# A change to a kernel

A Trainium2 kernel in raw Bass for eight cores. Each change is traced through the code before it is run; then its result is given, and at the end why.

## The inputs

From the reference program:

~~~python
kernel_name = 'mk_seq_preln_d2_jaxref_r8_fe4e90'
~~~

The reference program's inputs, by name, type and shape, before any split over the cores:

~~~text
L0_attn_hidden_states: float32 [4, 512, 256]
L0_attn_Wq: float32 [256, 2048]
L0_attn_Wk: float32 [256, 2048]
L0_attn_Wv: float32 [256, 2048]
L0_attn_conv_q: float32 [2048, 4]
L0_attn_conv_k: float32 [2048, 4]
L0_attn_conv_v: float32 [2048, 4]
L0_attn_Wf1: float32 [256, 128]
L0_attn_Wf2: float32 [128, 128]
L0_attn_Wb: float32 [256, 16]
L0_attn_A_log: float32 [16]
L0_attn_dt_bias: float32 [128]
L0_attn_Wg: float32 [256, 2048]
L0_attn_bg: float32 [2048]
L0_attn_norm_w: float32 [128]
L0_attn_Wo: float32 [2048, 256]
L0_ffn_router_w: float32 [256, 8]
L0_ffn_gate_w: float32 [8, 256, 256]
L0_ffn_up_w: float32 [8, 256, 256]
L0_ffn_down_w: float32 [8, 256, 256]
L0_ffn_shared_gate_w: float32 [256, 256]
L0_ffn_shared_up_w: float32 [256, 256]
L0_ffn_shared_down_w: float32 [256, 256]
L1_attn_Wq: float32 [256, 256]
L1_attn_bq: float32 [256]
L1_attn_Wk: float32 [256, 256]
L1_attn_bk: float32 [256]
L1_attn_Wv: float32 [256, 256]
L1_attn_bv: float32 [256]
L1_attn_Wo: float32 [256, 256]
L1_attn_bo: float32 [256]
L1_attn_slopes: float32 [16]
L1_ffn_positions: int32 [2, 128]
L1_ffn_ln1_w: float32 [256]
L1_ffn_ln2_w: float32 [256]
L1_ffn_q_w: float32 [3072, 256]
L1_ffn_kv_w: float32 [4160, 256]
L1_ffn_o_w: float32 [256, 2048]
L1_ffn_gate_w: float32 [16, 256]
L1_ffn_w1: float32 [16, 352, 256]
L1_ffn_w2: float32 [16, 256, 176]
L1_ffn_sh_gu_w: float32 [704, 256]
L1_ffn_sh_down_w: float32 [256, 352]
~~~

## The kernel

This version passes the check below. Parts that the changes do not touch are left out, as marked.

~~~python
from contextlib import ExitStack
import numpy as np
from concourse import mybir
P = 128
F32 = mybir.dt.float32
BF16 = mybir.dt.bfloat16
I32 = mybir.dt.int32
ALU = mybir.AluOpType
ACT = mybir.ActivationFunctionType
AX_X = mybir.AxisListType.X
B, T, D = 4, 512, 256
CORES = 8
PAIR = CORES // B
TPB = T // P
KC = D // P
# ... lines 16 to 18 left out
H = 16
BANK = 512
DH = 128
NG = 8
TAPS = 4
LEVELS = 7
HALF = P // 2
SMALL = 5
NEAR = 1 << SMALL
NEARS = P // NEAR
SLOTS = 4
GROUPS = H // SLOTS
CELLS = SLOTS * TPB
WIDE = SLOTS * T
# ... lines 33 to 40 left out
    def sb(name, shape, dt=F32):
        return ctx.enter_context(nc.sbuf_tensor(name, shape, dt))
    def ps(name, shape):
        return ctx.enter_context(nc.psum_tensor(name, shape, F32))
    def sem(name):
        return ctx.enter_context(nc.semaphore(name))
# ... lines 47 to 51 left out
        sb, ps, sem = pools(nc, ctx)
# ... lines 53 to 64 left out
def norm_block(nc, tag, X, XT, ident, eps, rms_weight=None, kept=None, rows_out=None, rms_eps=None,
# ... lines 66 to 68 left out
    with ExitStack() as ctx:
        sb, ps, sem = pools(nc, ctx)
# ... lines 71 to 82 left out
        bank = [ps(f"{tag}bank{t}", [P, KC, P]) for t in range(tiles)]
# ... lines 84 to 90 left out
        w_loaded = sem(tag + "w_loaded")
# ... lines 92 to 94 left out
        def _(sp):
            if rms:
                sp.dma_start(weight[:, :], rms_weight).then_inc(w_loaded, 16)
# ... lines 98 to 100 left out
        def _(dve):
# ... lines 102 to 133 left out
            if rms:
                dve.wait_ge(w_loaded, 16)
# ... lines 136 to 169 left out
class DecayWeights:
    LOADS = 5
    def __init__(self, nc, ctx, w):
        sb, ps, sem = pools(nc, ctx)
# ... lines 174 to 180 left out
    def load(self, eng):
# ... lines 182 to 185 left out
        eng.dma_start(self.dtb[:, :], w["L0_attn_dt_bias"].unsqueeze(1)).then_inc(self.loaded, 16)
        eng.dma_start(self.alog[:, :], w["L0_attn_A_log"].unsqueeze(1).broadcast_to([H, NG]).unsqueeze(2)
                      ).then_inc(self.loaded, 16)
class DeltaWeights:
    CONSTS = 4
    def __init__(self, nc, ctx, w, consts):
        sb, ps, sem = pools(nc, ctx)
# ... lines 193 to 197 left out
        self.near_eye = sb("near_eye", [P, NEAR])
        self.const_loaded = sem("const_loaded")
        self.w_loaded = sem("a_w_loaded")
        self.g_loaded = sem("g_loaded")
        self.w, self.consts = w, consts
    def load_vkq(self, eng, grp):
        for k, nm in enumerate(("Wv", "Wk", "Wq")):
            src = self.w["L0_attn_" + nm].rearrange("(c p) n -> p c n", p=P)
            eng.dma_start(self.W[:, k, :, :], src[:, :, group_columns(grp)]).then_inc(self.w_loaded, 16)
    def load_gate(self, eng, grp):
        src = self.w["L0_attn_Wg"].rearrange("(c p) n -> p c n", p=P)
        eng.dma_start(self.W[:, 3, :, :], src[:, :, group_columns(grp)]).then_inc(self.g_loaded, 16)
        eng.dma_start(self.bg[:, :], self.w["L0_attn_bg"].rearrange("(a n) -> a n", a=1)[:, group_columns(grp)]
                      .broadcast_to([P, SLOTS * DH])).then_inc(self.g_loaded, 16)
    def load_first(self, eng):
# ... lines 213 to 215 left out
        eng.dma_start(self.near_eye[:, :], self.consts["near_eye"]).then_inc(self.const_loaded, 16)
        eng.dma_start(self.nw[:, :], self.w["L0_attn_norm_w"].unsqueeze(1)).then_inc(self.const_loaded, 16)
# ... lines 218 to 220 left out
class Units:
# ... lines 222 to 225 left out
    def tile(self, x):
        return self.tiles[self.place[x] % len(self.tiles)]
    def free(self, x):
        n = self.place[x] - len(self.tiles)
        return self.taken[n] if n >= 0 else (self.written, 0)
    def full(self, x):
        return self.written, self.place[x] + 1
def delta_block(nc, X, XT, beta, ident, decay_dram, w, dw, gw):
    PRE = 3 * SLOTS
    NL = LEVELS + 2
    LOWER, UPPER = slice(0, HALF), slice(HALF, P)
    EIGHT = CELLS // 2
    with ExitStack() as ctx:
        sb, ps, sem = pools(nc, ctx)
        W, cw, nw, bg = gw.W, gw.cw, gw.nw, gw.bg
        mask, near_eye = gw.mask, gw.near_eye
        wo = sb("wo", [P, SLOTS, D])
        vkq = [sb(nm, [P, WIDE]) for nm in ("VT", "KT", "QT")]
        VT, KT, QT = vkq
        gate = sb("gate", [P, CELLS, DH])
        bv = sb("bv", [P, CELLS, DH])
# ... lines 247 to 254 stand in the diff
        Ysb = sb("Ysb", [P, CELLS, NEAR])
        B5 = sb("B5", [P, CELLS, NEAR])
        BY = sb("BY", [P, CELLS, HALF])
        Tm = sb("Tm", [P, CELLS, HALF])
        R = sb("R", [P, CELLS, P])
        Aqk = sb("Aqk", [P, CELLS, P])
        S = [sb(f"S{j}", [P, SLOTS, DH]) for j in range(2)]
# ... lines 262 to 271 left out
        brk = sb("brk", [P, CELLS])
# ... lines 273 to 283 left out
        bankY = ps("bankY", [P, BANK])
        bankD = ps("bankD", [P, BANK])
        bankT = ps("bankT", [P, BANK])
        bankZ = ps("bankZ", [P, BANK])
        P_written, Q_written, Y_written = sem("P_written"), sem("Q_written"), sem("Y_written")
        D_written, T_written, Z_written = sem("D_written"), sem("T_written"), sem("Z_written")
        const_loaded, w_loaded, g_loaded = gw.const_loaded, gw.w_loaded, gw.g_loaded
# ... lines 291 to 303 left out
        const_set, zero_set = sem("const_set"), sem("zero_set")
# ... lines 305 to 308 left out
        silu_done = sem("silu_done")
        gate_added, gate_done = sem("gate_added"), sem("gate_done")
        squared = sem("squared")
# ... lines 312 to 322 stand in the diff
        ysq_ready = sem("ysq_ready")
        yms_ready = sem("yms_ready")
        yms_step = sem("yms_step")
# ... lines 326 to 331 left out
        def p_units():
# ... lines 333 to 337 left out
            for g in range(GROUPS):
                more = g < GROUPS - 1
# ... lines 340 to 364 left out
        def y_units():
            order = []
            for g in range(GROUPS):
                order += [(("gate", g, b), (gate_added, TPB * g + b + 1)) for b in range(1, TPB, 2)]
                order += [(("a", g, l), (y_ready, (SMALL + 1) * g + l + 1)) for l in range(SMALL + 1)]
                order += [(("far", g, h), (far_y_ready, 2 * g + h + 1)) for h in range(2)]
                order += [(("y", g, c), (R1_ready, (TPB - 1) * g + c)) for c in range(1, TPB)]
            return order
        def d_units():
# ... lines 374 to 380 stand in the diff
        def t_units():
# ... lines 382 to 388 stand in the diff
            return order
        def z_units():
            def turn(g, c):
# ... lines 392 to 399 left out
        PU = Units(bankP, P_written, p_units())
        QU = Units(bankQ, Q_written, q_units())
        YU = Units([bankY], Y_written, y_units())
        DU = Units([bankD], D_written, d_units())
        TU = Units([bankT], T_written, t_units())
# ... lines 405 to 412 left out
        def upper(ap, s):
            return ap.rearrange("p i (n two s) -> p i n two s", two=2, s=s)[:, :, :, 1, :]
        def lower(ap, s):
            return ap.rearrange("p i (n two s) -> p i n two s", two=2, s=s)[:, :, :, 0, :]
        def flat(ap):
            return ap.rearrange("p a b -> p (a b)")
        def near(j):
            return slice(NEAR * j, NEAR * (j + 1))
        def cells(bank, n):
            return bank.rearrange("p (i n) -> p i n", n=n)
# ... lines 423 to 436 left out
        def _(sp):
# ... lines 438 to 444 left out
            def body(grp, more):
                def load_decay(k):
# ... lines 447 to 449 left out
                    elif grp and k == 0:
                        sp.wait_ge(*PU.full(("kt", grp - 1, SLOTS - 1)))
# ... lines 452 to 459 left out
                sp.wait_ge(*PU.full(("proj", grp, PRE - 1)))
                if more:
                    gw.load_vkq(sp, grp + 1)
                if grp:
                    sp.wait_ge(*PU.full(("out", grp - 1, TPB - 1)))
# ... lines 465 to 474 left out
        def _(pool):
# ... lines 476 to 485 left out
            for k in range(LEVELS):
# ... lines 487 to 494 left out
                then(nc.gpsimd.tensor_tensor(sv[:, :, 0, :], sv[:, :, 0, :],
                                             pv[:, :, 1, s - 1:s].broadcast_to([P, nb, s]), ALU.mult))
                then(nc.gpsimd.tensor_tensor(pv[:, :, 1, :], pv[:, :, 1, :],
                                             pv[:, :, 0, s - 1:s].broadcast_to([P, nb, s]), ALU.mult))
            nc.gpsimd.sem_inc(lev_ready, 1)
            def scale(k, grp):
                d = dec[:, k % 2, :]
                pool.wait_ge(dec_loaded[k % 2], loads_of(grp, k))
# ... lines 503 to 514 stand in the diff
                else:
                    nc.gpsimd.tensor_tensor(d, KT[:, :], d, ALU.mult).then_inc(scaled, 1)
            def norms(which, grp):
                pool.wait_ge(squared, 2 * SLOTS * grp + SLOTS * (which + 1))
                v = slice(which * CELLS, (which + 1) * CELLS)
                then(nc.gpsimd.tensor_scalar(ss[:, v], sq[:, v], 1e-6, None, ALU.add))
                then(nc.gpsimd.tensor_tensor(rr[:, v], ss[:, v], mhalf[:, :], ALU.pow))
                if which == 0:
                    bt = flat(beta[:, SLOTS * grp:SLOTS * (grp + 1), :])
                    if grp == 0:
                        pool.wait_ge(d_act, 5)
                    then(nc.gpsimd.tensor_tensor(brk[:, :], rr[:, v], bt, ALU.mult))
                    nc.gpsimd.tensor_tensor(cc[:, :], brk[:, :], rr[:, v], ALU.mult).then_inc(norm_ready, 1)
                else:
                    then(nc.gpsimd.tensor_scalar(rq[:, :], rr[:, v], float(DH) ** -0.5, None, ALU.mult))
                    then(nc.gpsimd.tensor_scalar(rq2[:, :], rq[:, :], 1.0 / DH, None, ALU.mult))
                    nc.gpsimd.tensor_tensor(rq2[:, :], rq2[:, :], rq[:, :], ALU.mult).then_inc(norm_ready, 1)
            def scale_y(c, grp):
# ... lines 533 to 538 left out
                nc.gpsimd.tensor_tensor(y1[c % 2][:, :, :], y1[c % 2][:, :, :],
                                        yscale[:, c, :].unsqueeze(2).broadcast_to([P, SLOTS, DH]),
                                        ALU.mult).then_inc(y_scaled, 1)
# ... lines 542 to 552 stand in the diff
                for k in (*range(4, LEVELS), LEVELS + 1, LEVELS):
                    scale(k, grp)
                pool.wait_ge(norm_ready, 2 * (grp + 1))
                for c in range(TPB):
                    scale_y(c, grp)
                    if more and c >= TPB - 2:
# ... lines 559 to 562 left out
        def _(act):
            act.wait_ge(const_loaded, 16 * gw.CONSTS)
            def tap(n, g):
                k, b = divmod(n, SLOTS)
                x = ("proj", g, n)
                act.wait_ge(*PU.full(x))
                nc.scalar.activation(vkq[k][:, b * T:(b + 1) * T], PU.tile(x)[:, :], ACT.Copy,
                                     scale=cw[:, k, SLOTS * g + b, TAPS - 1:TAPS]).then_inc(tap_done, 1)
            def silu(n, g):
                k, b = divmod(n, SLOTS)
                act.wait_ge(conv_step, (TAPS - 1) * (PRE * g + n + 1))
                v = vkq[k][:, b * T:(b + 1) * T]
                nc.scalar.activation(v, v, ACT.Silu).then_inc(silu_done, 1)
            act.wait_ge(d_f_mm, 1)
            nc.scalar.activation(FT, acc_f[:, :], ACT.Copy).then_inc(d_f_sb, 1)
            act.wait_ge(dw.loaded, 16 * dw.LOADS)
            nc.scalar.activation(rate[:, :], dw.alog[:, :], ACT.Exp).then_inc(rate_ready, 1)
            act.wait_ge(w_loaded, 48)
# ... lines 581 to 599 left out
            act.wait_ge(zero_set, 4)
            def take_y(grp, c):
                x = ("turn", grp, c)
                act.wait_ge(*ZU.full(x))
                if c >= 2:
                    act.wait_ge(*PU.full(("out", grp, c - 2)))
                nc.scalar.activation(flat(yT[c % 2][:, :, :]), bankZ[:, :], ACT.Copy,
                                     scale=nw[:, 0:1]).then_inc(yT_ready, 1)
            def body(grp, more):
                def squares(m):
                    units = norm_units(m)
                    x = ("norm", grp, m)
                    act.wait_ge(*units.full(x))
                    for i in range(4):
                        v = units.tile(x)[:, i * P:(i + 1) * P]
                        last = nc.scalar.activation(v, v, ACT.Square, accum_out=sq[:, 4 * m + i:4 * m + i + 1])
                    last.then_inc(squared, 1)
                def silu_gates(b):
# ... lines 618 to 623 stand in the diff
                    i = slice(EIGHT * h, EIGHT * (h + 1))
                    bank = QU.tile(x)[:, :].rearrange("p (i w n) -> p w i n", i=EIGHT, w=2)
                    nc.scalar.activation(B5[:, i, :], bank[:, 0], ACT.Copy)
                    nc.scalar.activation(Aqk[near(0), i, near(1)], bank[near(0), 1], ACT.Copy)
                    nc.scalar.activation(Aqk[near(2), i, near(3)], bank[near(2), 1], ACT.Copy
                                         ).then_inc(near_pairs_ready, 1)
                def take_far(b):
                    x = ("far", grp, b)
                    act.wait_ge(*QU.full(x))
                    i = slice(TPB * b, TPB * (b + 1))
                    bank = QU.tile(x)[LOWER, :].rearrange("p (i w n) -> p w i n", i=TPB, w=2)
                    nc.scalar.activation(BY[LOWER, i, :], bank[:, 0], ACT.Copy)
                    nc.scalar.activation(Aqk[LOWER, i, UPPER], bank[:, 1], ACT.Copy).then_inc(far_pairs_ready, 1)
                if grp:
                    tap(PRE - 1, grp)
                    silu(PRE - 1, grp)
                for m in range(2 * SLOTS):
                    squares(m)
                    if grp and m == 0:
# ... lines 643 to 656 stand in the diff
                last.then_inc(aqk_spread, 1)
                take_far(0)
                act.wait_ge(T_ready, SMALL * (grp + 1))
# ... lines 660 to 669 stand in the diff
                act.wait_ge(*TU.full(("join", grp)))
                for j in (0, 2):
                    last = nc.scalar.activation(R[near(j), :, near(j + 1)], cells(bankT[near(j), :], NEAR), ACT.Copy,
# ... lines 673 to 678 left out
                for h in range(2):
                    act.wait_ge(*TU.full(("far", grp, h)))
                    nc.scalar.activation(R[LOWER, EIGHT * h:EIGHT * (h + 1), UPPER], cells(bankT[LOWER, :], HALF),
                                         ACT.Copy, scale=-1.0).then_inc(r_whole, 1)
                for b in range(SLOTS):
                    x = ("kt", grp, b)
                    act.wait_ge(*PU.full(x))
                    nc.scalar.activation(flat(ktm[:, 4 * b:4 * b + 4, :]), PU.tile(x)[:, :], ACT.Copy
                                         ).then_inc(ktm_ready, 1)
                for c in range(TPB):
# ... lines 689 to 691 left out
                    act.wait_ge(*TU.full(("u", grp, c)))
# ... lines 693 to 718 left out
        def _(pe):
            def mm(out, lhsT, rhs, first=True, last=True):
                return nc.tensor.matmul(out, lhsT, rhs, start=first, stop=last)
            def project(n, g):
                k, b = divmod(n, SLOTS)
                x = ("proj", g, n)
                pe.wait_ge(*PU.free(x))
                for c in range(KC):
                    last = mm(PU.tile(x)[:, :], W[:, k, c, b * DH:(b + 1) * DH], XT[:, c, :], c == 0, c == KC - 1)
                last.then_inc(P_written, 1)
            def y_turn(grp, c):
                pe.wait_ge(*ZU.free(("turn", grp, c)))
# ... lines 731 to 734 left out
            def y_out(grp, c):
                x = ("out", grp, c)
                pe.wait_ge(yT_ready, TPB * grp + c + 1)
                pe.wait_ge(*PU.free(x))
# ... lines 739 to 745 left out
            pe.wait_ge(w_loaded, 48)
            project(0, 0)
            pe.wait_ge(d_f_sb, 1)
            mm(acc_g[:, :], dw.wf2[:, :], FT).then_inc(d_g_mm, 1)
# ... lines 750 to 756 left out
            pe.wait_ge(zero_set, 4)
            pe.wait_ge(const_loaded, 16 * gw.CONSTS)
            pe.wait_ge(d_act, 5)
            def body(grp, more):
                def gates(b):
                    units = gate_units(b)
                    x = ("gate", grp, b)
                    pe.wait_ge(*units.free(x))
# ... lines 765 to 767 left out
                def norm(m):
# ... lines 769 to 772 left out
                    pe.wait_ge(*units.free(x))
# ... lines 774 to 778 left out
                def turn_values(b):
                    x = ("vt", grp, b)
                    pe.wait_ge(*PU.free(x))
                    for i in range(4):
                        t = 4 * b + i
                        last = nc.tensor.transpose(PU.tile(x)[:, i * P:(i + 1) * P], VT[:, t * P:(t + 1) * P],
                                                   ident[:, :])
                    last.then_inc(P_written, 1)
                def tokens(t, j):
                    return slice(t * P + NEAR * j, t * P + NEAR * (j + 1))
                def diagonal():
                    x = ("diag", grp)
                    pe.wait_ge(silu_done, PRE * (grp + 1))
                    pe.wait_ge(*QU.free(x))
# ... lines 793 to 797 left out
                def pairs(l):
# ... lines 799 to 802 left out
                    pe.wait_ge(*QU.free(x))
# ... lines 804 to 810 left out
                def near_pairs(h):
                    x = ("near", grp, h)
                    pe.wait_ge(scaled, NL * grp + SMALL + 1)
                    pe.wait_ge(q_scaled, LEVELS * grp + SMALL + 1)
                    pe.wait_ge(*QU.free(x))
                    for i in range(EIGHT):
                        t = EIGHT * h + i
                        for rows_ in (LOWER, UPPER):
                            of = t * P + rows_.start
# ... lines 820 to 823 left out
                def far_pairs(b):
# ... lines 825 to 827 left out
                    pe.wait_ge(*QU.free(x))
                    for i in range(TPB):
                        of = (TPB * b + i) * P
                        out = QU.tile(x)[LOWER, i * P:(i + 1) * P]
                        last = mm(out.rearrange("p (w n) -> p w n", w=2), KQ[0][:, 0, of:of + HALF],
                                  KQ[0][:, :, of + HALF:of + P])
# ... lines 834 to 864 stand in the diff
                    pe.wait_ge(*YU.free(("a", grp, SMALL)))
                    for t in range(CELLS):
                        for j in (0, 2):
                            last = mm(bankY[near(j + 1), t * NEAR:(t + 1) * NEAR], B5[near(j), t, :], Tc[near(j), t, :])
                    last.then_inc(Y_written, 1)
                def join_b():
                    pe.wait_ge(y_ready, (SMALL + 1) * (grp + 1))
                    pe.wait_ge(R_ready, SMALL * (grp + 1))
                    pe.wait_ge(*DU.free(("join", grp)))
# ... lines 874 to 876 left out
                    pe.wait_ge(*TU.free(("join", grp)))
# ... lines 878 to 881 left out
                    last.then_inc(T_written, 1)
                def far_a(h):
                    pe.wait_ge(far_pairs_ready, SLOTS * grp + 2 * (h + 1))
                    pe.wait_ge(tm_spread, grp + 1)
                    pe.wait_ge(tm_joined, grp + 1)
                    pe.wait_ge(*YU.free(("far", grp, h)))
                    for i in range(EIGHT):
                        t = EIGHT * h + i
                        last = mm(bankY[UPPER, i * HALF:(i + 1) * HALF], BY[LOWER, t, :], Tm[LOWER, t, :])
# ... lines 891 to 897 stand in the diff
                        t = EIGHT * h + i
                        last = mm(bankT[LOWER, i * HALF:(i + 1) * HALF], BY[UPPER, t, :], R[UPPER, t, UPPER])
                    last.then_inc(T_written, 1)
                def turn_keys(b):
                    x = ("kt", grp, b)
                    pe.wait_ge(scaled, NL * grp + LEVELS + 1)
                    pe.wait_ge(*PU.free(x))
# ... lines 905 to 925 left out
                norm(4)
                norm(5)
                diagonal()
# ... lines 929 to 944 stand in the diff
                        near_pairs(0)
                        near_pairs(1)
# ... lines 947 to 952 stand in the diff
                far_a(0)
                far_a(1)
                far_b(0)
# ... lines 956 to 959 left out
                for c in range(TPB):
# ... lines 961 to 963 left out
                    if c:
                        pe.wait_ge(S_ready, (TPB - 1) * grp + c)
                        pe.wait_ge(*YU.free(("y", grp, c)))
# ... lines 967 to 977 left out
                    else:
                        pe.wait_ge(bv_ready, SLOTS * (grp + 1))
                    pe.wait_ge(*TU.free(("u", grp, c)))
# ... lines 981 to 983 left out
                    last.then_inc(T_written, 1)
# ... lines 985 to 987 left out
                    if c < TPB - 1:
                        x = ("s", grp, c)
                        pe.wait_ge(*QU.free(x))
# ... lines 991 to 994 left out
                    pe.wait_ge(*DU.free(("o", grp, c)))
                    if c == 0:
                        pe.wait_ge(aqk_spread, grp + 1)
# ... lines 998 to 1013 left out
            y_out(GROUPS - 1, TPB - 2)
            y_turn(GROUPS - 1, TPB - 1)
            y_out(GROUPS - 1, TPB - 1)
# ... lines 1017 to 1024 stand in the diff
            dve.wait_ge(const_loaded, 16 * gw.CONSTS)
            def conv_tap(n, g, j):
                k, b = divmod(n, SLOTS)
# ... lines 1028 to 1036 left out
            def conv(n, g):
                for j in range(1, TAPS):
                    conv_tap(n, g, j)
            def add_out(grp, c):
                x = ("out", grp, c)
                dve.wait_ge(*PU.full(x))
                nc.vector.tensor_tensor(X[:, c, :], PU.tile(x)[:, 0:D], X[:, c, :], ALU.add).then_inc(added, 1)
            def mean_squares(grp, c):
                dve.wait_ge(ysq_ready, SLOTS * (TPB * grp + c + 1))
                dve.wait_ge(norm_ready, 2 * (grp + 1))
# ... lines 1047 to 1071 left out
            def body(grp, more):
                dve.wait_ge(g_loaded, 32 * (grp + 1))
                def add_gates(b):
                    units = gate_units(b)
                    x = ("gate", grp, b)
                    dve.wait_ge(*units.full(x))
                    nc.vector.tensor_tensor(chunk_of(gate[:, :, :], b), cells(units.tile(x)[:, :], DH),
                                            cells(bg[:, :], DH), ALU.add).then_inc(gate_added, 1)
                def scale_q(k):
                    dve.wait_ge(dec_loaded[k % 2], loads_of(grp, k))
# ... lines 1082 to 1092 stand in the diff
                    nc.vector.tensor_tensor(Aqc[:, :, :], cells(QU.tile(x)[:, :], NEAR),
                                            near_eye[:, :].unsqueeze(1).broadcast_to([P, CELLS, NEAR]),
                                            ALU.mult).then_inc(diag_ready, 1)
                def take_pairs(l):
                    x = ("pairs", grp, l)
                    s = 1 << l
# ... lines 1099 to 1107 stand in the diff
                    dve.wait_ge(*YU.full(("a", grp, l)))
                    nc.vector.tensor_tensor(Ysb[:, :, :], cells(bankY[:, :], NEAR),
                                            cc[:, :].unsqueeze(2).broadcast_to([P, CELLS, NEAR]),
# ... lines 1111 to 1129 stand in the diff
                add_gates(0)
                if grp:
                    scale_q(0)
# ... lines 1133 to 1139 left out
                add_gates(3)
                if not grp:
                    scale_q(0)
# ... lines 1143 to 1167 stand in the diff
                    nc.vector.tensor_tensor(BY[UPPER, i, :], cells(bankY[UPPER, :], HALF),
                                            cc[UPPER, i].unsqueeze(2).broadcast_to([HALF, EIGHT, HALF]),
                                            ALU.mult).then_inc(far_y_ready, 1)
                dve.wait_ge(gate_done, TPB * (grp + 1))
                dve.wait_ge(scaled, NL * (grp + 1))
                for c in range(TPB):
                    if c:
                        dve.wait_ge(*YU.full(("y", grp, c)))
# ... lines 1176 to 1188 left out
                    if c < TPB - 1:
                        x = ("s", grp, c)
                        bank = QU.tile(x)
                        dve.wait_ge(*QU.full(x))
                        if c == 0:
                            nc.vector.tensor_copy(flat(S[0][:, :, :]), bank[:, :]).then_inc(S_ready, 1)
# ... lines 1195 to 1204 left out
                    dve.wait_ge(*DU.full(("o", grp, c)))
                    if c >= 2:
                        dve.wait_ge(*ZU.full(("turn", grp, c - 2)))
# ... lines 1208 to 1220 left out
        sb, ps, sem = pools(nc, ctx)
# ... lines 1222 to 1300 left out
        sb, ps, sem = pools(nc, ctx)
# ... lines 1302 to 1327 left out
        sb, ps, sem = pools(nc, ctx)
# ... lines 1329 to 1493 left out
        sb, ps, sem = pools(nc, ctx)
# ... lines 1495 to 1498 left out
        self.bv, self.bo = (sb("c_b" + x, [P, D]) for x in "vo")
# ... lines 1500 to 1514 left out
def alibi_block(nc, X, XT, ident, qk_dram, aw, prefetch):
# ... lines 1516 to 1525 left out
    R = 6
# ... lines 1527 to 1536 left out
    with ExitStack() as ctx:
        sb, ps, sem = pools(nc, ctx)
# ... lines 1539 to 1705 left out
        def _(act):
            def take_turn(u):
                act.wait_ge(t_written, u + 1)
                nc.scalar.activation(pT[u % PT][:, :, :], bank_t[u % 2][:, :].rearrange("p (j q) -> p j q", q=P),
                                     ACT.Copy).then_inc(t_taken[u % 2], 1)
            for u in range(UNITS + VALUE):
# ... lines 1712 to 1720 left out
                if v >= 0 and v % GU == GU - 1:
# ... lines 1722 to 1725 left out
                    nc.scalar.activation(oraw[g % 2][:, :], bank_o[g % 2][:, :], ACT.Copy).then_inc(o_taken, 1)
        @block.vector
        def _(dve):
# ... lines 1729 to 1734 left out
            def cut_part(m, step):
# ... lines 1736 to 1742 left out
                elif step == 1:
                    nc.vector.tensor_tensor(x[:, :], x[:, :], part[:, 0, :], ALU.subtract).then_inc(cut, 1)
                elif step == 2:
                    nc.vector.tensor_scalar(part[:, 1, :], x[:, :], 1.0, None, ALU.mult).then_inc(cut, 1)
                else:
                    nc.vector.tensor_tensor(part[:, 2, :], x[:, :], part[:, 1, :], ALU.subtract).then_inc(cut_done, 1)
# ... lines 1749 to 1765 left out
            def take_scores(u):
# ... lines 1767 to 1769 left out
                if u >= R:
                    dve.wait_ge(t_written, u - R + 1)
# ... lines 1772 to 1774 left out
                nc.vector.tensor_tensor_reduce(out=s[u % R][:, :], in0=bank_s[u % SB][:, :],
                                               in1=table[:, h % TABLES, off:off + T], scale=1.0, scalar=3.0e38,
                                               op0=ALU.add, op1=ALU.min,
                                               accum_out=nmax[:, u % R:u % R + 1]).then_inc(s_taken, 1)
# ... lines 1779 to 1804 left out
class LatentWeights:
    BUFFERS = 3
    def __init__(self, nc, ctx, w, consts):
        sb, ps, sem = pools(nc, ctx)
# ... lines 1809 to 1814 left out
        self.w_loaded = [sem(f"l_w_loaded{j}") for j in range(self.BUFFERS)]
        self.wo_loaded = [sem(f"l_wo_loaded{j}") for j in range(self.BUFFERS)]
    def load(self, eng, grp):
        j = grp % self.BUFFERS
        for k, (nm, first) in enumerate((("q_wT", 0), ("kv_wT", 0), ("kv_wT", H * NOPE))):
            a = first + grp * SLOTS * NOPE
            eng.dma_start(self.W[j][:, k, :, :],
                          self.w["L1_ffn_" + nm].rearrange("(c p) n -> p c n", p=P)[:, :, a:a + SLOTS * NOPE]
                          ).then_inc(self.w_loaded[j], 16)
# ... lines 1824 to 1830 left out
        for grp in range(1, self.BUFFERS):
            self.load(eng, grp)
def latent_block(nc, X, HID, XT, X_own, HID_own, ident, lw, prefetch):
# ... lines 1834 to 1849 left out
    with ExitStack() as ctx:
        sb, ps, sem = pools(nc, ctx)
        W, wo, pick, mask = lw.W, lw.wo, lw.pick, lw.mask
        mask_loaded, pick_loaded, w_loaded, wo_loaded = lw.mask_loaded, lw.pick_loaded, lw.w_loaded, lw.wo_loaded
# ... lines 1854 to 1885 left out
        def _(pe):
# ... lines 1887 to 1895 left out
            def project(x):
                kind, i = x
                bank = use(x)
                grp, a = divmod(i, TPB if kind == "v" else SLOTS)
                if a == 0:
                    pe.wait_ge(w_loaded[grp % WB], 48 * (grp // WB + 1))
                m = W[grp % WB]
                for c in range(KC):
                    flags = {"start": c == 0, "stop": c == KC - 1}
                    if kind == "q":
                        last = nc.tensor.matmul(bank[:, 0:QW], m[:, 0, c, a * NOPE:(a + 1) * NOPE],
                                                XT_own[:, c, :], **flags)
                    elif kind == "k":
                        last = nc.tensor.matmul(bank[:, :], m[:, 1, c, a * NOPE:(a + 1) * NOPE],
                                                XT[:, c, :], **flags)
                    else:
                        last = nc.tensor.matmul(bank[:, :], XT[:, c, a * P:(a + 1) * P], m[:, 2, c, :], **flags)
                last.then_inc(p_written, 1)
# ... lines 1914 to 1942 left out
            def out(h):
                grp, a = divmod(h, SLOTS)
                bank = use(("out", h))
# ... lines 1946 to 1971 left out
        def _(act):
            def copy(x):
                kind, i = x
                bank = bank_p[place[x] % 2]
# ... lines 1976 to 1986 left out
            for h in range(H):
# ... lines 1988 to 2002 left out
                nc.scalar.activation(oT[h % 2][:, :, :], bank_o[h % 2][:, :, :], ACT.Copy).then_inc(o_taken, 1)
# ... lines 2004 to 2006 left out
        def _(dve):
# ... lines 2008 to 2020 left out
            for to, of in ((HID_own, HID), (X_own, X)):
                for i in range(OWN):
                    nc.vector.tensor_copy(to[:, i, :], of[:, even[i], :]).then_inc(first_kept, 1)
# ... lines 2024 to 2029 left out
            for h in range(H):
# ... lines 2031 to 2049 left out
                bank = bank_p[place["out", h] % 2]
# ... lines 2051 to 2067 left out
        sb, ps, sem = pools(nc, ctx)
# ... lines 2069 to 2113 left out
def constants(half):
# ... lines 2115 to 2120 left out
    near_eye = (p[:, None] % NEAR == np.arange(NEAR)[None, :]).astype(np.float32)
# ... lines 2122 to 2142 left out
def layouts(x):
# ... lines 2144 to 2149 left out
    conv = [x["L0_attn_conv_" + m].reshape(H, P, TAPS).transpose(1, 0, 2) for m in "vkq"]
# ... lines 2151 to 2201 left out
~~~

## The check

Each version is built for the chip and then run in the instruction-level simulator with its race detector on. The run must end, and the outputs must be finite and agree with the reference within bounds. A version can fail by a data race, a semaphore race, a deadlock, NaN or inf, wrong values, a read of memory that it has not written, or a refusal by the build. The simulator fills memory that was never written with NaN and refuses most reads of bytes that still belong to an earlier tile. The race detector takes semaphore waits and drains, with what follows from them, as order. Queue order serves between TensorE's matmuls and transposes, except in the row-tile case below; on another engine it does not order a compute instruction's write after an earlier compute instruction's read, whatever the distance. It also counts as data races, when nothing orders them, two engines on one PSUM bank and 32-partition quadrant, reads included; two matmuls from different row tiles of one tiling mode into one bank and quadrant; and two Pool instructions in which different Q7 cores both read or both write the same 16 partitions, the cores being counted from each operand's start partition. A wait on an engine's compute instruction covers its earlier compute instructions. Most reads of SBUF or PSUM bytes last written under another tensor's name are refused, padding included.

## Change 1, to the kernel above

~~~diff
--- before.py
+++ after.py
@@ -247,8 +247,9 @@
         ktm = sb("ktm", [P, CELLS, DH])
         dec = sb("dec", [P, 2, WIDE])
         KQ = [sb(f"KQ{j}", [P, 2, WIDE]) for j in range(2)]
-        KQP = sb("KQP", [P, 2, WIDE])
+        KQP = KQ[1]
         Bc = [sb(f"Bc{l}", [P, CELLS, NEAR]) for l in range(SMALL)]
+        Bd = [sb(f"Bd{j}", [P, CELLS, P]) for j in range(2)]
         Aqc = sb("Aqc", [P, CELLS, NEAR])
         Tc = sb("Tc", [P, CELLS, NEAR])
         Rc = sb("Rc", [P, CELLS, NEAR])
@@ -312,11 +313,12 @@
         scaled, q_scaled, q_last = sem("scaled"), sem("q_scaled"), sem("q_last")
         norm_ready = sem("norm_ready")
         bv_ready, ktm_ready = sem("bv_ready"), sem("ktm_ready")
-        diag_ready, pairs_ready = sem("diag_ready"), sem("pairs_ready")
+        diag_ready, pairs_ready, b_ready = sem("diag_ready"), sem("pairs_ready"), sem("b_ready")
         near_pairs_ready, far_pairs_ready = sem("near_pairs_ready"), sem("far_pairs_ready")
         y_ready, far_y_ready = sem("y_ready"), sem("far_y_ready")
         T_ready, R_ready = sem("T_ready"), sem("R_ready")
-        aqk_spread, tm_spread, r_spread = sem("aqk_spread"), sem("tm_spread"), sem("r_spread")
+        aqk_spread, tm_spread, R_spread = sem("aqk_spread"), sem("tm_spread"), sem("R_spread")
+        Bd_spread, R_cleared = sem("Bd_spread"), sem("R_cleared")
         tm_joined, r_joined, r_whole = sem("tm_joined"), sem("r_joined"), sem("r_whole")
         R1_ready, U_ready, S_ready = sem("R1_ready"), sem("U_ready"), sem("S_ready")
         y_gated = sem("y_gated")
@@ -374,7 +376,7 @@
             order = []
             for g in range(GROUPS):
                 order += [(("gate", g, b), (gate_added, TPB * g + b + 1)) for b in range(0, TPB, 2)]
-                order += [(("t", g, l), (T_ready, SMALL * g + l + 1)) for l in range(SMALL)]
+                order += [(("t", g, l), (T_ready, SMALL * g + l + 1)) for l in range(1, SMALL)]
                 order += [(("join", g), (tm_joined, g + 1))]
                 order += [(("o", g, c), (y_gated, TPB * g + c + 1)) for c in range(TPB)]
             return order
@@ -382,7 +384,6 @@
             order = []
             for g in range(GROUPS):
                 order += [(("norm", g, m), (squared, 2 * SLOTS * g + m + 1)) for m in range(0, 2 * SLOTS, 2)]
-                order += [(("r", g, l), (R_ready, SMALL * g + l + 1)) for l in range(SMALL)]
                 order += [(("join", g), (r_joined, g + 1))]
                 order += [(("far", g, h), (r_whole, 2 * g + h + 1)) for h in range(2)]
                 order += [(("u", g, c), (U_ready, TPB * g + c + 1)) for c in range(TPB)]
@@ -503,12 +504,13 @@
                 if k < LEVELS:
                     if k >= 2:
                         pool.wait_ge(*QU.full(("pairs", grp, k - 2)))
+                    elif grp and k:
+                        pool.wait_ge(*DU.full(("o", grp - 1, TPB - 1)))
                     elif grp:
-                        pool.wait_ge(*QU.full(("near", grp - 1, 1) if k else ("far", grp - 1, SLOTS - 1)))
+                        pool.wait_ge(*QU.full(("far", grp - 1, SLOTS - 1)))
                     nc.gpsimd.tensor_tensor(KQ[k % 2][:, 0, :], KT[:, :], d, ALU.mult).then_inc(scaled, 1)
                 elif k == LEVELS:
-                    if grp:
-                        pool.wait_ge(*DU.full(("o", grp - 1, TPB - 1)))
+                    pool.wait_ge(*QU.full(("near", grp, 1)))
                     nc.gpsimd.tensor_copy(pend[:, :], d.rearrange("p (t n) -> p t n", n=P)[:, :, P - 1])
                     nc.gpsimd.tensor_tensor(KQP[:, 0, :], KT[:, :], d, ALU.mult).then_inc(scaled, 1)
                     nc.gpsimd.tensor_tensor(KQP[:, 1, :], QT[:, :], d, ALU.mult).then_inc(q_last, 1)
@@ -542,11 +544,14 @@
             pool.wait_ge(silu_done, 2 * SLOTS)
             scale(0, 0)
             def body(grp, more):
+                norms(0, grp)
                 if grp == 0:
-                    norms(0, grp)
                     scale(1, grp)
                 else:
-                    norms(0, grp)
+                    pool.wait_ge(*TU.full(("u", grp - 1, TPB - 1)))
+                    for j in (0, 2):
+                        nc.gpsimd.memset(R[near(j), :, near(j + 1)], 0.0)
+                    nc.gpsimd.memset(R[LOWER, :, UPPER], 0.0).then_inc(R_cleared, 1)
                 scale(2, grp)
                 scale(3, grp)
                 norms(1, grp)
@@ -618,6 +623,23 @@
                     act.wait_ge(gate_added, TPB * grp + b + 1)
                     v = chunk_of(gate[:, :, :], b)
                     nc.scalar.activation(v, v, ACT.Silu).then_inc(gate_done, 1)
+                def spread_b(l):
+                    k = SMALL * grp + l
+                    act.wait_ge(b_ready, k + 1)
+                    if k >= 2:
+                        act.wait_ge(*YU.full(("a", *divmod(k - 2, SMALL))))
+                    for j in range(NEARS):
+                        last = nc.scalar.activation(Bd[k % 2][near(j), :, near(j)], Bc[l][near(j), :, :], ACT.Copy)
+                    last.then_inc(Bd_spread, 1)
+                def spread_r(l):
+                    s = 1 << l
+                    act.wait_ge(R_ready, SMALL * grp + l + 1)
+                    for j in range(NEARS):
+                        to, of = R[near(j), :, near(j)], Rc[near(j), :, :]
+                        if l:
+                            to, of = upper(to, s), upper(of, s)
+                        last = nc.scalar.activation(to, of, ACT.Copy)
+                    last.then_inc(R_spread, 1)
                 def take_near(h):
                     x = ("near", grp, h)
                     act.wait_ge(*QU.full(x))
@@ -643,14 +665,23 @@
                         take_y(grp - 1, TPB - 1)
                 for b in range(TPB):
                     silu_gates(b)
-                if more:
-                    act.wait_ge(w_loaded, 48 * (grp + 2))
-                    for n in range(SLOTS):
-                        tap(n, grp + 1)
-                        if n:
-                            silu(n - 1, grp + 1)
+                spread_b(0)
+                spread_b(1)
+                for l in range(SMALL - 1):
+                    spread_r(l)
+                    if l + 2 < SMALL:
+                        spread_b(l + 2)
+                    if more and l >= 2:
+                        if l == 2:
+                            act.wait_ge(w_loaded, 48 * (grp + 2))
+                        tap(l - 2, grp + 1)
+                        if l > 2:
+                            silu(l - 3, grp + 1)
                 take_near(0)
                 take_near(1)
+                if more:
+                    tap(SMALL - 3, grp + 1)
+                    silu(SMALL - 4, grp + 1)
                 act.wait_ge(pairs_ready, SMALL * (grp + 1))
                 for j in range(NEARS):
                     last = nc.scalar.activation(Aqk[near(j), :, near(j)], Aqc[near(j), :, :], ACT.Copy)
@@ -660,10 +691,10 @@
                 nc.scalar.activation(Tm[near(0), :, near(0)], Tc[near(0), :, :], ACT.Copy)
                 nc.scalar.activation(Tm[near(1), :, near(1)], Tc[near(1), :, :], ACT.Copy).then_inc(tm_spread, 1)
                 take_far(1)
-                act.wait_ge(R_ready, SMALL * (grp + 1))
-                for j in range(NEARS):
-                    last = nc.scalar.activation(R[near(j), :, near(j)], Rc[near(j), :, :], ACT.Copy)
-                last.then_inc(r_spread, 1)
+                spread_r(SMALL - 1)
+                if more:
+                    tap(SLOTS - 1, grp + 1)
+                    silu(SLOTS - 2, grp + 1)
                 act.wait_ge(*DU.full(("join", grp)))
                 nc.scalar.activation(Tm[near(1), :, near(0)], cells(bankD[near(1), :], NEAR), ACT.Copy,
                                      scale=-1.0).then_inc(tm_joined, 1)
@@ -834,31 +865,23 @@
                     last.then_inc(Q_written, 1)
                 def merge_a(l):
                     x = ("a", grp, l)
-                    pe.wait_ge(pairs_ready, SMALL * grp + l + 1)
+                    pe.wait_ge(Bd_spread, SMALL * grp + l + 1)
                     if l:
                         pe.wait_ge(T_ready, SMALL * grp + l)
                     pe.wait_ge(*YU.free(x))
                     for t in range(CELLS):
-                        for j in range(NEARS):
-                            last = mm(bankY[near(j), t * NEAR:(t + 1) * NEAR], Bc[l][near(j), t, :],
-                                      Tc[near(j), t, :] if l else near_eye[near(j), :])
+                        last = mm(bankY[:, t * NEAR:(t + 1) * NEAR], Bd[(SMALL * grp + l) % 2][:, t, :],
+                                  Tc[:, t, :] if l else near_eye[:, :])
                     last.then_inc(Y_written, 1)
                 def merge_b(l):
                     pe.wait_ge(y_ready, (SMALL + 1) * grp + l + 1)
-                    if l:
-                        pe.wait_ge(R_ready, SMALL * grp + l)
+                    pe.wait_ge(R_spread, SMALL * grp + l)
+                    if grp:
+                        pe.wait_ge(R_cleared, grp)
                     pe.wait_ge(*DU.free(("t", grp, l)))
                     for t in range(CELLS):
-                        for j in range(NEARS):
-                            last = mm(bankD[near(j), t * NEAR:(t + 1) * NEAR],
-                                      Rc[near(j), t, :] if l else near_eye[near(j), :], Ysb[near(j), t, :])
+                        last = mm(bankD[:, t * NEAR:(t + 1) * NEAR], R[:, t, :], Ysb[:, t, :])
                     last.then_inc(D_written, 1)
-                    pe.wait_ge(*TU.free(("r", grp, l)))
-                    for t in range(CELLS):
-                        for j in range(NEARS):
-                            last = mm(bankT[near(j), t * NEAR:(t + 1) * NEAR], Ysb[near(j), t, :],
-                                      Rc[near(j), t, :] if l else near_eye[near(j), :])
-                    last.then_inc(T_written, 1)
                 def join_a():
                     pe.wait_ge(near_pairs_ready, 2 * (grp + 1))
                     pe.wait_ge(T_ready, SMALL * (grp + 1))
@@ -891,7 +914,7 @@
                     last.then_inc(Y_written, 1)
                 def far_b(h):
                     pe.wait_ge(far_y_ready, 2 * grp + h + 1)
-                    pe.wait_ge(r_spread, grp + 1)
+                    pe.wait_ge(R_spread, SMALL * (grp + 1))
                     pe.wait_ge(r_joined, grp + 1)
                     pe.wait_ge(*TU.free(("far", grp, h)))
                     for i in range(EIGHT):
@@ -929,16 +952,18 @@
                 pairs(0)
                 norm(6)
                 norm(7)
-                for b in range(SLOTS):
-                    turn_values(b)
                 pairs(1)
                 for l in range(SMALL):
                     merge_a(l)
-                    if more and l < SLOTS:
-                        if l == 0:
+                    if l < 2:
+                        turn_values(2 * l)
+                        turn_values(2 * l + 1)
+                    elif more:
+                        if l == 2:
                             pe.wait_ge(w_loaded, 48 * (grp + 2))
-                        project(l, grp + 1)
-                    merge_b(l)
+                        project(l - 2, grp + 1)
+                    if l:
+                        merge_b(l)
                     if l + 2 < SMALL:
                         pairs(l + 2)
                     elif l + 2 == SMALL:
@@ -947,6 +972,8 @@
                 far_pairs(0)
                 far_pairs(1)
                 join_a()
+                if more:
+                    project(SLOTS - 1, grp + 1)
                 join_b()
                 far_pairs(2)
                 far_pairs(3)
@@ -1017,8 +1044,9 @@
         @block.vector
         def _(dve):
             for l in range(SMALL):
-                last = nc.vector.memset(Bc[l][:, :, :], 0.0)
-            last.then_inc(zero_set, 1)
+                nc.vector.memset(Bc[l][:, :, :], 0.0)
+            nc.vector.memset(Bd[0][:, :, :], 0.0)
+            nc.vector.memset(Bd[1][:, :, :], 0.0).then_inc(zero_set, 1)
             nc.vector.memset(R[:, :, :], 0.0).then_inc(zero_set, 1)
             nc.vector.memset(Aqk[:, :, :], 0.0).then_inc(zero_set, 1)
             nc.vector.memset(Tm[:, :, :], 0.0).then_inc(zero_set, 1)
@@ -1082,11 +1110,19 @@
                     dve.wait_ge(silu_done, PRE * (grp + 1))
                     if k >= 2:
                         dve.wait_ge(*QU.full(("pairs", grp, k - 2)))
+                    elif grp and k:
+                        dve.wait_ge(*DU.full(("o", grp - 1, TPB - 1)))
                     elif grp:
-                        dve.wait_ge(*QU.full(("near", grp - 1, 1) if k else ("far", grp - 1, SLOTS - 1)))
+                        dve.wait_ge(*QU.full(("far", grp - 1, SLOTS - 1)))
                     s = 1 << k
                     nc.vector.tensor_tensor(up(KQ[k % 2][:, 1, :], s), up(QT[:, :], s), up(dec[:, k % 2, :], s),
                                             ALU.mult).then_inc(q_scaled, 1)
+                def take_values(b):
+                    x = ("vt", grp, b)
+                    dve.wait_ge(*PU.full(x))
+                    nc.vector.tensor_tensor(bv[:, 4 * b:4 * b + 4, :], cells(PU.tile(x)[:, :], DH),
+                                            brk[:, 4 * b:4 * b + 4].unsqueeze(2).broadcast_to([P, 4, DH]),
+                                            ALU.mult).then_inc(bv_ready, 1)
                 def take_diagonal():
                     x = ("diag", grp)
                     dve.wait_ge(*QU.full(x))
@@ -1099,9 +1135,14 @@
                     own = mask[:, l, :].unsqueeze(1).broadcast_to([P, CELLS, NEAR // 2])
                     own = own.rearrange("p i (n s) -> p i n s", s=s)
                     dve.wait_ge(*QU.full(x))
-                    dve.wait_ge(diag_ready, grp + 1)
+                    if l:
+                        dve.wait_ge(pairs_ready, SMALL * grp + l)
+                    else:
+                        dve.wait_ge(diag_ready, grp + 1)
+                    if grp:
+                        dve.wait_ge(Bd_spread, SMALL * (grp - 1) + l + 1)
                     bank = QU.tile(x)[:, :].rearrange("p (i w n s) -> p w i n s", i=CELLS, w=2, s=s)
-                    nc.vector.tensor_tensor(upper(Bc[l][:, :, :], s), bank[:, 0], own, ALU.mult)
+                    nc.vector.tensor_tensor(upper(Bc[l][:, :, :], s), bank[:, 0], own, ALU.mult).then_inc(b_ready, 1)
                     nc.vector.copy_predicated(upper(Aqc[:, :, :], s), own.bitcast(I32), bank[:, 1]
                                               ).then_inc(pairs_ready, 1)
                 def take_a(l):
@@ -1111,19 +1152,19 @@
                                             ALU.mult).then_inc(y_ready, 1)
                 def take_b(l):
                     s = 1 << l
-                    eye = near_eye[:, :].unsqueeze(1).broadcast_to([P, CELLS, NEAR])
-                    dve.wait_ge(*DU.full(("t", grp, l)))
-                    t, d = Tc[:, :, :], cells(bankD[:, :], NEAR)
+                    t = Tc[:, :, :]
                     if l:
-                        nc.vector.tensor_tensor(lower(t, s), lower(t, s), lower(d, s), ALU.subtract).then_inc(T_ready, 1)
+                        x = ("t", grp, l)
+                        dve.wait_ge(*DU.full(x))
+                        nc.vector.tensor_tensor(lower(t, s), lower(t, s), lower(cells(bankD[:, :], NEAR), s),
+                                                ALU.subtract).then_inc(T_ready, 1)
                     else:
-                        nc.vector.tensor_tensor(t, eye, d, ALU.subtract).then_inc(T_ready, 1)
-                    dve.wait_ge(*TU.full(("r", grp, l)))
-                    r, d = Rc[:, :, :], cells(bankT[:, :], NEAR)
-                    if l:
-                        nc.vector.tensor_tensor(upper(r, s), upper(r, s), upper(d, s), ALU.subtract).then_inc(R_ready, 1)
-                    else:
-                        nc.vector.tensor_tensor(r, eye, d, ALU.subtract).then_inc(R_ready, 1)
+                        dve.wait_ge(y_ready, (SMALL + 1) * grp + 1)
+                        nc.vector.tensor_tensor(t, near_eye[:, :].unsqueeze(1).broadcast_to([P, CELLS, NEAR]),
+                                                Ysb[:, :, :], ALU.subtract).then_inc(T_ready, 1)
+                    dve.wait_ge(T_ready, SMALL * grp + l + 1)
+                    dve.wait_ge(R_spread, SMALL * grp + l)
+                    nc.vector.transpose(flat(Rc[:, :, :]), flat(t)).then_inc(R_ready, 1)
                 if grp:
                     mean_squares(grp - 1, TPB - 1)
                     conv(PRE - 1, grp)
@@ -1143,25 +1184,24 @@
                     scale_q(1)
                 take_diagonal()
                 take_pairs(0)
-                dve.wait_ge(norm_ready, 2 * grp + 1)
-                for b in range(SLOTS):
-                    x = ("vt", grp, b)
-                    dve.wait_ge(*PU.full(x))
-                    nc.vector.tensor_tensor(bv[:, 4 * b:4 * b + 4, :], cells(PU.tile(x)[:, :], DH),
-                                            brk[:, 4 * b:4 * b + 4].unsqueeze(2).broadcast_to([P, 4, DH]),
-                                            ALU.mult).then_inc(bv_ready, 1)
                 scale_q(2)
                 take_pairs(1)
+                dve.wait_ge(norm_ready, 2 * grp + 1)
                 for l in range(SMALL):
                     take_a(l)
-                    if more and l:
-                        conv(l - 1, grp + 1)
                     take_b(l)
                     if l + 3 < LEVELS:
                         scale_q(l + 3)
+                    if l < 2:
+                        take_values(2 * l)
+                        take_values(2 * l + 1)
+                    elif more:
+                        conv(l - 2, grp + 1)
                     if l + 2 < SMALL:
                         take_pairs(l + 2)
                 take_a(SMALL)
+                if more:
+                    conv(SLOTS - 1, grp + 1)
                 for h in range(2):
                     dve.wait_ge(*YU.full(("far", grp, h)))
                     i = slice(EIGHT * h, EIGHT * (h + 1))
~~~

### Trace

1. The hunks in order.
- Tiles: `KQP` becomes `KQ[1]`. `Bd` adds two [128,16,128] fp32 tiles.
- Semaphores: `b_ready`, `R_spread`, `Bd_spread` and `R_cleared` are new; `r_spread` goes.
- `d_units` loses ("t",g,0). `t_units` loses all five ("r",g,l).
- Pool: the waits of `scale` move for k=1 and k=7. Three memsets clear blocks of `R` from group 1 on.
- ACT: `spread_b` and `spread_r` are added. The taps and silus of the next group move in between them.
- PE: `merge_a` and `merge_b` work over 128 rows. `turn_values` and `project` move.
- DVE: `Bd` memsets, `take_values`, new waits in `take_pairs`, and a `take_b` that uses a transpose. The loop over l is reordered.

2. Space. The old `KQP` was 2·2048·4 = 16384 bytes per partition. `Bd` is 2·16·128·4 = 16384 bytes. The net change is zero.

3. `KQP = KQ[1]`. Does k=7 overwrite k=5 data that is still in use? Pool waits for `QU.full(("near", grp, 1))`, the last reader of `KQ[1]` at k=5; `far_pairs` reads `KQ[0]`. Going back, k=1 of the next group waits on Pool and DVE for `DU.full(("o", grp - 1, TPB - 1))`, and that wait covers the earlier PE reads. `pend` is copied after near(grp,1), which PE issues after every matmul of the previous group. The alias is ordered.

4. Unit counts. With "t" starting at l=1, `merge_b` runs only under `if l:`, so `D_written` gets four increments for the four "t" entries of a group. No "r" entry and no "r" matmul remain on `bankT`. The startup increments of `zero_set` are Bd[1], R, Aqk and Tm, four in all, which matches `zero_set, 4`.

5. Arithmetic of the new merge. At l=0 the old D was near_eye^T·Ysb = Ysb, so `T = eye - Ysb` is the same. The old R was the transpose of T in each 32-block. The DVE transpose works on independent 32×32 blocks (the Trainium skill's Vector engine page), and `flat` gives [128,512], 16 blocks across. The entries changed at level l lie in lower columns of T, hence in upper columns of Rc at lower rows, so copying `upper(of, s)` into `R` is enough.

6. Overwrites around `Rc` and `Tc`. The transpose at level l waits for `R_spread` ≥ 5g+l, so ACT has read the previous `Rc`. The write of `Tc` at level l waits for D of level l. That follows `R_spread` 5g+l on PE, and so the transpose of level l−1. These are ordered.

7. `Bd` and `Bc`. `spread_b` waits for `YU.full` of the merge two back before it reuses Bd[k%2]. `take_pairs` waits for `Bd_spread` ≥ 5(g−1)+l+1 before it overwrites Bc[l]. The off-diagonal parts of `Bd` are zeroed at the start.

8. Engine orders in group 0 (`more` is true, since GROUPS = 4).
- DVE before the loop: take_pairs(0), scale_q(2), take_pairs(1).
- DVE l=0: take_a(0), take_b(0), scale_q(3), take_values(0), take_values(1), take_pairs(2).
- DVE l=1: take_a(1), take_b(1), scale_q(4), take_values(2), take_values(3), take_pairs(3).
- DVE l=2: take_a(2), take_b(2), scale_q(5), `conv(l - 2, grp + 1)` = conv(0,1), then take_pairs(4).
- ACT: spread_b(0), spread_b(1); l=0: spread_r(0), spread_b(2); l=1: spread_r(1), spread_b(3); l=2: spread_r(2), spread_b(4), then tap(0,1).

9. First trips. merge_a(0) needs `Bd_spread` 1. take_pairs(0) gives `b_ready` 1 and spread_b(0) follows. spread_b(1) needs `b_ready` 2, which comes before the DVE loop. take_b(0) gives `R_ready` 1, spread_r(0) gives `R_spread` 1, and merge_b(1) runs. spread_b(2) needs `b_ready` 3, from take_pairs(2) at the end of DVE's l=0. spread_b(3) needs 4, from the end of l=1. Both trips go through.

10. The middle trip, l=2. Can ACT reach tap(0,1) before DVE needs it? `if l + 2 < SMALL: spread_b(l + 2)` holds for 4 < 5, so spread_b(4) is issued before the tap. It has k=4 and executes `act.wait_ge(b_ready, k + 1)`, that is `b_ready` ≥ 5. Each take_pairs adds one, and after DVE's l=1 the count is 4. The fifth increment belongs to take_pairs(4), which stands after conv(0,1) in the same DVE queue.

11. What conv(0,1) waits for. The body of `conv_tap` is left out. The taps of j=1..3 work on the slice of `vkq` that `tap` writes with the last tap's weight and marks with `tap_done`; `silu` then waits for three `conv_step` per slice. A convolution step that adds to that slice must follow `tap_done` for (0,1). The only printed call that makes tap(0, grp+1) in group 0 is `tap(l - 2, grp + 1)` at l=2, behind spread_b(4). The cycle is:
- ACT: spread_b(4) waits for `b_ready` 5, held by take_pairs(4);
- DVE: take_pairs(4) stands behind conv(0,1);
- DVE: conv(0,1) waits for tap(0,1);
- ACT: tap(0,1) stands behind spread_b(4).

12. Could another engine break it? PE at l=2 issues merge_a(2), project(0,1), merge_b(2), and pairs(4), which needs `scaled` and `q_scaled`. It can supply both, since scale_q(5) lies before conv. But PE increments neither `b_ready` nor `tap_done`. ACT and DVE each run a queue in order, so neither can step past its wait. In the old order ACT's taps had no `b_ready` wait ahead of them; the removed order carried no such loop.

13. The Pool memsets, group 1 onward. `R[near(2), :, near(3)]` starts at partition 64, so, counted from its start, core 0 writes partitions 64-79, while the full-width `cc` product before it and scale(2) after it write them with core 4. `R_cleared` is waited for only by PE in merge_b, so no wait orders these Pool instructions. By the check's rule this would count as a data race, yet the run has to reach group 1 for it.

14. Weighing. The cycle of step 11 lies in group 0, does not depend on timing, and is met before the Pool clash of step 13. The one unseen line is the tap wait inside `conv_tap`; without it the convolution would race with ACT. The forecast is that the run stops with ACT at spread_b(4) and DVE at conv(0,1), with the Pool memset race as the second candidate.

Verdict before the run: it deadlocks (chance of passing: 4 in 100).

### Result

The version deadlocked.

~~~text
DeadlockException: Deadlock detected!
simulate(): machine quiescent with 9 timeline(s) still parked — deadlock:
  Core 0: DVE waits for ACT, ACT waits for DVE.
  Core 0: DVE is stuck at I-6275 (TensorScalarPtr, kernel.py:1062): tap_done (Sem138) is 12 and must be >= 13. ACT I-944 (Activation, kernel.py:574) would add 1, but comes 6 instructions after I-937, where ACT is stuck; 35 more instructions would add to it.
  Core 0: ACT is stuck at I-937 (EventSemaphore, just before kernel.py:632): b_ready (Sem152) is 4 and must be >= 5. DVE I-6282 (TensorTensor, kernel.py:1145) would add 1, but comes 4 instructions after I-6275, where DVE is stuck; 15 more instructions would add to it.
  Core 0: PE is stuck at I-2469 (EventSemaphore, just before kernel.py:752): y_ready (Sem155) is 3 and must be >= 4. DVE I-6285 (TensorTensor, kernel.py:1150) would add 1, but comes 6 instructions after I-6275, where DVE is stuck; 20 more instructions would add to it.
  Core 0: SP is stuck at I-244 (DMACopy, kernel.py:458): q_scaled (Sem145) is 6 and must be >= 7. DVE I-6294 (TensorTensor, kernel.py:1118) would add 1, but comes 11 instructions after I-6275, where DVE is stuck; 21 more instructions would add to it.
  Core 0: PL is stuck at I-522 (TensorTensor, kernel.py:518): dec_loaded0 (Sem136) is 256 and must be >= 320. SP I-244 (DMACopy, kernel.py:458) would add 16, but 
~~~

## Trying a fix

Steps 10 and 11 found this cycle: DVE holds `tap_done` at 12 of 13, ACT `b_ready` at 4 of 5. While ACT keeps spread_b(4) ahead of tap(0,1), `take_pairs(4)` must precede `conv(0, 1)`. To order step 13's Pool clash, waits go on both sides of the `R` memsets, here `norm_ready` and `R_cleared`.

~~~diff
--- before.py
+++ after.py
@@ -550,7 +550,9 @@
                 else:
                     pool.wait_ge(*TU.full(("u", grp - 1, TPB - 1)))
+                    pool.wait_ge(norm_ready, 2 * grp + 1)
                     for j in (0, 2):
                         nc.gpsimd.memset(R[near(j), :, near(j + 1)], 0.0)
                     nc.gpsimd.memset(R[LOWER, :, UPPER], 0.0).then_inc(R_cleared, 1)
+                    pool.wait_ge(R_cleared, grp)
                 scale(2, grp)
                 scale(3, grp)
@@ -1196,8 +1198,8 @@
                         take_values(2 * l)
                         take_values(2 * l + 1)
-                    elif more:
-                        conv(l - 2, grp + 1)
                     if l + 2 < SMALL:
                         take_pairs(l + 2)
+                    if more and l >= 2:
+                        conv(l - 2, grp + 1)
                 take_a(SMALL)
                 if more:
~~~

`take_pairs(4)` needs only `pairs(4)`, which PE issues without any convolution of the next group beyond its own projections, so `b_ready` reaches 5 and the tap follows. The Pool waits count 2·grp+1 and grp, both given by earlier Pool instructions, so they cannot hang. No count or space changes. The later taps 2 and 3 precede their convolutions' needs. The remaining risk is in left-out lines, chiefly the bank order of `p_units`, and in a fault that appears only from group 1. Chance of passing: 77 in 100.

The patched version passed the check.

The run confirms that no deadlock is left; it was not run on a chip. The patch cures the cycle and keeps the change, giving up the Pool overlap around the memsets. "DVE holds `tap_done`" and "ACT `b_ready`" name the waiting engines: in the message DVE waits for `tap_done`, which ACT would raise, and ACT waits for `b_ready`, which DVE would raise. "needs only `pairs(4)`" is false: `take_pairs(4)` also waits for `pairs_ready` and, from group 1, `Bd_spread`. No run tested the two Pool waits alone, so their need is not proven. No other printed place needs mending.

## Why change 1 failed

The deciding rule is that each queue runs in order and a wait holds what follows. The message shows it, and the Trainium skill's PSUM page calls the ScalarE and VectorE queues strict FIFO, so a chip would hang too (not run). Before the change ACT's taps 0 to 3 of the next group stood ahead of any wait on the current group's pairs. For Pool, the check's rule is that two instructions in which different cores both write, or both read, the same 16 partitions need a wait or an explicit drain between them.

The trace in hindsight. The forecast was right. Steps 8, 10 and 11 decided it. Step 6 overstates: `take_b(0)` has no D to wait for, and its write of `Tc` waits for `y_ready`, so that sentence holds only from l=1 on. In step 12, `It can supply both` is wrong of PE: `scaled` comes from Pool and `q_scaled` from DVE. Step 11 inferred the tap wait, since the body of `conv_tap` is left out; the message confirms it. Step 12 inferred the waits of pairs(4) from left-out lines; the message names no such wait.

Step 13's second fault, the Pool memset starting at partition 64, was never reached before the patch, so no message shows it. The patched version keeps those partial memsets and puts a wait before and after them.

To carry over. When work is moved in between waits on one in-order queue, write both engines' orders for each trip side by side and check that no wait stands ahead of the instruction that its own producer is waiting for; here the first trip with a tap, l=2, shows it.
